# A change to a kernel

A Trainium2 kernel in Tile for eight cores. Each change is traced through the code before it is run; then its result is given, and at the end why.

## The inputs

From the reference program:

~~~python
kernel_name = 'mk_hybrid_d1_jaxref_r4_739cc8'
~~~

The reference program's inputs, by name, type and shape, before any split over the cores:

~~~text
L0_attn_a_x: bfloat16 [8, 512, 256]
L0_attn_a_attn_W: bfloat16 [256, 512]
L0_attn_a_attn_b: bfloat16 [512]
L0_attn_a_freq_W: bfloat16 [512, 64]
L0_attn_a_freq_b: bfloat16 [64]
L0_attn_a_out_W: bfloat16 [128, 256]
L0_attn_a_out_b: bfloat16 [256]
L0_attn_a_proj_W: bfloat16 [256, 256]
L0_attn_a_proj_b: bfloat16 [256]
L0_attn_a_identity: bfloat16 [256]
L0_attn_b_Wq: bfloat16 [256, 256]
L0_attn_b_Wk: bfloat16 [256, 256]
L0_attn_b_Wv: bfloat16 [256, 256]
L0_attn_b_Wo: bfloat16 [256, 256]
L0_attn_b_gamma: bfloat16 [16]
L0_attn_b_beta: bfloat16 [16]
L0_ffn_Wg: bfloat16 [256, 1024]
L0_ffn_bg: bfloat16 [1024]
L0_ffn_Wu: bfloat16 [256, 1024]
L0_ffn_bu: bfloat16 [1024]
L0_ffn_Wd: bfloat16 [1024, 256]
L0_ffn_bd: bfloat16 [256]
L0_ffn_Wq: bfloat16 [256, 512]
L0_ffn_keys: bfloat16 [4, 64, 2, 64]
L0_ffn_down_embed: bfloat16 [1024, 256]
L0_ffn_up_embed: bfloat16 [1024, 256]
~~~

## The kernel

This version passes the check below.

~~~python
import math
from concourse import mybir
import concourse.tile as tile
AF = mybir.ActivationFunctionType
ALU = mybir.AluOpType
AX = mybir.AxisListType
F32 = mybir.dt.float32
BF = mybir.dt.bfloat16
I32 = mybir.dt.int32
T, C, NF = 512, 256, 64
NG, GT = 2, 256
MAGIC = 12582912.0
INV2PI = 1.0 / (2.0 * math.pi)
TWOPI = 6.2831845
def input_shard_spec():
    return {"L0_attn_a_x": (("core_a", "core_b", "hbm"), None, None)}
def kernel(tc, ins, outs):
    nc = tc.nc
    out = outs[0]
    I = {k[3:]: v[:] for k, v in ins.items()}
    ve, ac, pe, po = nc.vector, nc.scalar, nc.tensor, nc.gpsimd
    from contextlib import ExitStack
    with ExitStack() as st:
        cst = st.enter_context(tc.tile_pool(name="cst", bufs=1))
        wk = st.enter_context(tc.tile_pool(name="wk", bufs=2))
        ps1 = st.enter_context(tc.psum_pool(name="ps1", bufs=4))
        ps2 = st.enter_context(tc.psum_pool(name="ps2", bufs=2))
        def one(name, shape=(128, 512), dt=F32):
            return ps1.tile(list(shape), dt, name=name, tag="one")
        def two(name, shape=(128, 2, 512), dt=F32):
            return ps2.tile(list(shape), dt, name=name, tag="two")
        x = cst.tile([128, 4, C], BF, name="x")
        nc.sync.dma_start(out=x[:], in_=I["attn_a_x"][0].rearrange("(c p) d -> p c d", p=128))
        attnW = cst.tile([128, 2, 512], BF, name="attnW")
        nc.sync.dma_start(out=attnW[:], in_=I["attn_a_attn_W"].rearrange("(k p) n -> p k n", p=128))
        fw = cst.tile([128, 4, NF], BF, name="fw")
        nc.sync.dma_start(out=fw[:], in_=I["attn_a_freq_W"].rearrange("(k p) n -> p k n", p=128))
        outW = cst.tile([128, C], BF, name="outW")
        nc.sync.dma_start(out=outW[:], in_=I["attn_a_out_W"])
        rows = cst.tile([32, 128], BF, name="rows")
        po.memset(rows[:], 0.0)
        ro = lambda a, n, src: nc.sync.dma_start(out=rows[a:a + n, :], in_=src)
        ro(0, 4, I["attn_a_attn_b"].rearrange("(m p) -> m p", p=128))
        ro(4, 8, I["ffn_bg"].rearrange("(m p) -> m p", p=128))
        ro(12, 8, I["ffn_bu"].rearrange("(m p) -> m p", p=128))
        ro(20, 2, I["attn_a_out_b"].rearrange("(m p) -> m p", p=128))
        ro(22, 2, I["attn_a_identity"].rearrange("(m p) -> m p", p=128))
        for r, nm in ((24, "attn_b_gamma"), (25, "attn_b_beta")):
            nc.sync.dma_start(
                out=rows[r:r + 1, :].rearrange("o (a f) -> o a f", f=16),
                in_=I[nm].rearrange("(o a f) -> o a f", o=1, a=1).broadcast_to([1, 8, 16]))
        zb = cst.tile([1, 2, 2, C], BF, name="zb")
        for c in range(2):
            nc.sync.dma_start(out=zb[:, 0, c, :], in_=I["attn_a_out_b"].rearrange("(o n) -> o n", o=1))
        biasl = cst.tile([128, 128], BF, name="biasl")
        po.memset(biasl[:], 0.0)
        fbr = cst.tile([1, 128], BF, name="fbr")
        for d in (0, 64):
            nc.sync.dma_start(out=fbr[:, d:d + 64], in_=I["attn_a_freq_b"].rearrange("(o n) -> o n", o=1))
        projW = cst.tile([128, 2, C], BF, name="projW")
        nc.sync.dma_start(out=projW[:], in_=I["attn_a_proj_W"].rearrange("(k p) n -> p k n", p=128))
        projb = cst.tile([128, C], BF, name="projb")
        nc.sync.dma_start(out=projb[:], in_=I["attn_a_proj_b"].partition_broadcast(128))
        Wq = cst.tile([128, 2, 512], BF, name="Wq")
        for k in range(2):
            for p in range(2):
                nc.sync.dma_start(
                    out=Wq[:, k, :].rearrange("q (h p n) -> q h p n", h=4, p=2)[:, :, p, :],
                    in_=I["ffn_Wq"][k * 128:(k + 1) * 128, p * 256:(p + 1) * 256].rearrange(
                        "q (h n) -> q h n", h=4))
        keys = cst.tile([128, 2, 128], BF, name="keys")
        nc.sync.dma_start(out=keys[:], in_=I["ffn_keys"].rearrange("(a h) k p n -> (h k) a (p n)", a=2))
        down = cst.tile([128, 8, C], BF, name="down")
        nc.sync.dma_start(out=down[:], in_=I["ffn_down_embed"].rearrange("(e p) d -> p e d", p=128))
        up = cst.tile([128, 8, C], BF, name="up")
        nc.sync.dma_start(out=up[:], in_=I["ffn_up_embed"].rearrange("(e p) d -> p e d", p=128))
        Wg = cst.tile([128, 2, 1024], BF, name="Wg")
        nc.sync.dma_start(out=Wg[:], in_=I["ffn_Wg"].rearrange("(k p) n -> p k n", p=128))
        Wu = cst.tile([128, 2, 1024], BF, name="Wu")
        nc.sync.dma_start(out=Wu[:], in_=I["ffn_Wu"].rearrange("(k p) n -> p k n", p=128))
        Wd = cst.tile([128, 8, C], BF, name="Wd")
        nc.sync.dma_start(out=Wd[:], in_=I["ffn_Wd"].rearrange("(e p) d -> p e d", p=128))
        bd = cst.tile([1, C], BF, name="bd")
        nc.sync.dma_start(out=bd[:], in_=I["ffn_bd"].rearrange("(o n) -> o n", o=1))
        bW = {}
        for nm in ("Wq", "Wk", "Wv", "Wo"):
            bW[nm] = cst.tile([128, 2, C], BF, name="b" + nm)
            nc.sync.dma_start(out=bW[nm][:], in_=I["attn_b_" + nm].rearrange("(k p) n -> p k n", p=128))
        idf = cst.tile([128, 128], F32, name="idf")
        po.memset(idf[:], 1.0)
        po.affine_select(out=idf[:], in_=idf[:], pattern=[[-1, 128]], compare_op=ALU.is_equal,
                         fill=0.0, base=0, channel_multiplier=1)
        ident = cst.tile([128, 128], BF, name="ident")
        po.tensor_copy(out=ident[:], in_=idf[:])
        triu = cst.tile([128, 128], BF, name="triu")
        po.memset(triu[:], 1.0)
        po.affine_select(out=triu[:], in_=triu[:], pattern=[[1, 128]], compare_op=ALU.is_ge,
                         fill=0.0, base=0, channel_multiplier=-1)
        ones1 = cst.tile([1, 128], BF, name="ones1")
        po.memset(ones1[:], 1.0)
        steps = cst.tile([128, 1024], BF, name="steps")
        po.memset(steps[:], 0.0)
        po.memset(steps[0:1, :], 1.0)
        po.memset(steps[32:33, :], 1.0)
        po.memset(steps[64:65, 0:512], 1.0)
        mhalf = cst.tile([128, 2], F32, name="mhalf")
        po.memset(mhalf[:], -0.5)
        magic = cst.tile([128, 1], F32, name="magic")
        po.memset(magic[:], MAGIC)
        pidx = cst.tile([128, 1], I32, name="pidx")
        po.iota(pidx[:], pattern=[[0, 1]], base=0, channel_multiplier=1)
        warm = cst.tile([128, 512], BF, name="warm")
        ve.memset(warm[:], 1.0)
        def warm_up(n):
            pj = one("warm")
            for _ in range(n):
                pe.matmul(pj[:], lhsT=warm[:, 0:128], rhs=warm[:], start=True, stop=True)
        warm_up(24)
        def transposes(dst, pieces, name, ev):
            n = len(pieces)
            pt = one("pt_" + name, (128, 1024), BF)
            for i, p in enumerate(pieces):
                pe.transpose(pt[:, i * 128:(i + 1) * 128], p, ident[:])
            ev(dst, pt[:, 0:n * 128])
        cpa = lambda d, s: ac.copy(d, s)
        cpv = lambda d, s: ve.tensor_copy(d, s)
        cols = cst.tile([128, 32], F32, name="cols")
        ptr = one("pt_rows", (128, 32), BF)
        pe.transpose(ptr[:], rows[:], ident[0:32, 0:32])
        ve.tensor_copy(cols[:], ptr[:])
        colb = cst.tile([128, 32], BF, name="colb")
        ve.tensor_copy(colb[:], ptr[:])
        fwd = cst.tile([128, 4, 2, NF], BF, name="fwd")
        for d in range(2):
            ve.tensor_scalar(fwd[:, :, d, :], fw[:], INV2PI, None, op0=ALU.mult)
        fwdf = fwd[:].rearrange("p k d n -> p k (d n)")
        outWT = cst.tile([128, 2, 128], BF, name="outWT")
        transposes(outWT[:].rearrange("p k n -> p (k n)"), [outW[:, 0:128], outW[:, 128:256]], "ow", cpv)
        zw = cst.tile([128, 512], BF, name="zw")
        ve.tensor_copy(zw[:, 0:C], outW[:])
        pm = one("pm", (128, 2, 128))
        for j, a in ((0, 2), (1, 0)):
            for k in range(2):
                pe.matmul(pm[:, j, :], lhsT=outWT[:, k, :], rhs=fwdf[:, a + k, :], start=k == 0, stop=k == 1)
        ve.tensor_copy(zw[:, C:], pm[:].rearrange("p a b -> p (a b)"))
        pc = one("pc", (1, 3, 128))
        for j, (a, col) in enumerate(((2, 20), (0, 20), (0, 22))):
            for k in range(2):
                pe.matmul(pc[:, j, :], lhsT=colb[:, col + k:col + k + 1], rhs=fwdf[:, a + k, :],
                          start=k == 0, stop=k == 1)
        for c in range(2):
            ve.tensor_copy(zb[:, 1, c, :], pc[:, 0:2, :].rearrange("p a b -> p (a b)"))
        ve.tensor_scalar(biasl[0:1, :], fbr[:], INV2PI, None, op0=ALU.mult)
        ve.memset(biasl[32:33, 64:128], 0.25)
        ve.tensor_copy(biasl[64:65, :], pc[:, 2, :])
        def layernorm_T(src, name):
            mv = wk.tile([128, 2, 2], F32, name="mv")
            for c in range(2):
                stt = wk.tile([128, 6], F32, name="bst")
                ve.bn_stats(stt[:], src[:, c, :])
                ve.bn_aggr(mv[:, c, :], stt[:])
            rs = wk.tile([128, 2], F32, name="rs")
            ve.tensor_scalar(rs[:], mv[:, :, 1], 1e-5, None, op0=ALU.add)
            po.tensor_tensor(rs[:], rs[:], mhalf[:], op=ALU.pow)
            nm = wk.tile([128, 2], F32, name="nm")
            ve.scalar_tensor_tensor(nm[:], mv[:, :, 0], -1.0, rs[:], op0=ALU.mult, op1=ALU.mult)
            h = wk.tile([128, 2, C], BF, name="h")
            for c in range(2):
                ac.activation(h[:, c, :], src[:, c, :], AF.Identity, scale=rs[:, c:c + 1], bias=nm[:, c:c + 1])
            pt = one("pt_h", (128, 2, GT), BF)
            for k in range(2):
                for c in range(2):
                    pe.transpose(pt[:, k, c * 128:(c + 1) * 128], h[:, c, k * 128:(k + 1) * 128], ident[:])
            hT = wk.tile([128, 2, GT], BF, name="hT")
            ac.copy(hT[:], pt[:])
            return hT
        qT = cst.tile([128, 2, T], BF, name="qT")
        vT = cst.tile([128, 2, T], BF, name="vT")
        xr = cst.tile([128, 4, C], F32, name="xr")
        for g in range(NG):
            gs = slice(g * GT, (g + 1) * GT)
            hT = layernorm_T(x[:, 2 * g:2 * g + 2, :], "a")
            pq = two("pq")
            for m in range(4):
                for k in range(2):
                    pe.matmul(pq[:, m // 2, (m % 2) * GT:(m % 2 + 1) * GT],
                              lhsT=attnW[:, k, m * 128:(m + 1) * 128], rhs=hT[:, k, :], start=k == 0, stop=k == 1)
            for m in range(4):
                dst = (qT if m < 2 else vT)[:, m % 2, gs]
                src = pq[:, m // 2, (m % 2) * GT:(m % 2 + 1) * GT]
                if m < 2:
                    ac.activation(dst, src, AF.Identity, bias=cols[:, m:m + 1])
                else:
                    ve.tensor_scalar(dst, src, cols[:, m:m + 1], None, op0=ALU.add)
            po.tensor_tensor(xr[:, 2 * g:2 * g + 2, :], x[:, 2 * g:2 * g + 2, :],
                             projb[:].unsqueeze(1).broadcast_to([128, 2, C]), op=ALU.add)
        hist = {}
        zt = {}
        def scan_b(i, g):
            zt[g] = z = two("z")
            for j in range(2 if i < 8 else 1):
                pe.matmul(z[:, j, :], lhsT=ones1[:], rhs=zb[:, j].rearrange("o c n -> o (c n)"), start=True,
                          stop=False, skip_group_check=True)
        def scan_f(i, g):
            n = 1 << i
            t0 = g * GT
            f = one("f", (128, GT))
            mm = [(f[:, :], biasl[:, :], steps[:, 512 - n + t0:512 - n + t0 + GT])]
            if i == 0:
                for k in range(2):
                    mm.append((f[:, :], fwdf[:, 2 + k, :], qT[:, k, t0:t0 + GT]))
                    lo = max(0, n - t0)
                    mm.append((f[:, lo:], fwdf[:, k, :], qT[:, k, t0 + lo - n:t0 + GT - n]))
            else:
                for c in range(4):
                    lo, hi = max(t0, c * 128 + n), min(t0 + GT, c * 128 + n + 128)
                    if lo < hi:
                        Pc, dc = hist[i - 1, c // 2]
                        mm.append((f[:, lo - t0:hi - t0], Pc[:, c % 2, 128:256],
                                   dc[:, c % 2, lo - n - c * 128:hi - n - c * 128]))
                Pc, dc = hist[i - 1, g]
                for c in range(2):
                    mm.append((f[:, c * 128:c * 128 + 128], Pc[:, c, 0:128], dc[:, c, :]))
            for j, (o, l, r) in enumerate(mm):
                pe.matmul(o, lhsT=l, rhs=r, start=j == 0, stop=j == len(mm) - 1, skip_group_check=True)
            km = wk.tile([128, GT], F32, name="km")
            ac.activation(km[:], f[:], AF.Identity, bias=magic[:, 0:1])
            rr = wk.tile([128, GT], F32, name="rr")
            ve.scalar_tensor_tensor(rr[:], km[:], MAGIC, f[:], op0=ALU.subtract, op1=ALU.subtract)
            sc = wk.tile([128, GT], BF, name="sc")
            ac.activation(sc[:], rr[:], AF.Sin, scale=-TWOPI)
            return sc
        def scan_z(i, g, sc):
            z = zt[g]
            for j in range(2 if i < 8 else 1):
                for c in range(2):
                    pe.matmul(z[:, j, c * C:(c + 1) * C], lhsT=sc[:, c * 128:(c + 1) * 128],
                              rhs=zw[:, j * C:(j + 1) * C], start=False, stop=True, skip_group_check=True)
            mx = wk.tile([128, 2], F32, name="mx")
            ve.tensor_reduce(mx[:], z[:, 0, :].rearrange("p (c n) -> p c n", c=2), axis=AX.X, op=ALU.max,
                             apply_absolute_value=True)
            r = wk.tile([128, 2], F32, name="r")
            ve.tensor_scalar(r[:], mx[:], 1e-6, None, op0=ALU.add)
            ve.reciprocal(r[:], r[:])
            if i < 8:
                Pn = wk.tile([128, 2, 256], BF, name="P%d" % g, bufs=3)
                ac.copy(Pn[:].rearrange("p c n -> p (c n)"), z[:, 1, :])
                dn = wk.tile([128, 2, 128], BF, name="dg%d" % g, bufs=3)
                ve.tensor_scalar(dn[:, 0, :], ident[:], r[:, 0:1], None, op0=ALU.mult)
                ac.activation(dn[:, 1, :], ident[:], AF.Copy, scale=r[:, 1:2])
                hist[i, g] = Pn, dn
            else:
                zT = one("zT", (128, 2, GT))
                for m in range(2):
                    pe.matmul(zT[:, m, :], lhsT=outW[:, m * 128:(m + 1) * 128], rhs=sc[:], start=True, stop=True)
                Y = wk.tile([128, 2, GT], BF, name="Y")
                for m in range(2):
                    ve.scalar_tensor_tensor(Y[:, m, :], zT[:, m, :], cols[:, 20 + m:21 + m],
                                            vT[:, m, g * GT:(g + 1) * GT], op0=ALU.add, op1=ALU.mult)
                pa = one("pa", (128, 2, C))
                for c in range(2):
                    for k in range(2):
                        pe.matmul(pa[:, c, :], lhsT=Y[:, k, c * 128:(c + 1) * 128], rhs=projW[:, k, :],
                                  start=k == 0, stop=k == 1)
                for c in range(2):
                    ve.scalar_tensor_tensor(xr[:, 2 * g + c, :], pa[:, c, :], r[:, c:c + 1],
                                            xr[:, 2 * g + c, :], op0=ALU.mult, op1=ALU.add)
        units = [(i, g) for i in range(9) for g in range(NG)]
        with tc.manual_schedule(engines={mybir.EngineType.PE}):
            scan_b(*units[0])
            sc_of = {units[0]: scan_f(*units[0])}
            scan_b(*units[1])
            sc_of[units[1]] = scan_f(*units[1])
            for k, u in enumerate(units):
                scan_z(*u, sc_of.pop(u))
                if 0 < k and k + 1 < len(units):
                    sc_of[units[k + 1]] = scan_f(*units[k + 1])
                if k + 2 < len(units):
                    scan_b(*units[k + 2])
        par = cst.tile([128, 2], F32, name="par")
        pari = cst.tile([128, 1], I32, name="pari")
        ve.tensor_scalar(pari[:], pidx[:], 16, None, op0=ALU.bitwise_and)
        ve.tensor_copy(par[:, 1:2], pari[:])
        ve.tensor_scalar(par[:, 1:2], par[:, 1:2], 1.0 / 16.0, None, op0=ALU.mult)
        ve.tensor_scalar(par[:, 0:1], par[:, 1:2], -1.0, 1.0, op0=ALU.mult, op1=ALU.add)
        gb = cst.tile([128, 2, 2], F32, name="gb")
        for e in range(2):
            ve.tensor_scalar(gb[:, e, :], cols[:, 24:26], par[:, e:e + 1], None, op0=ALU.mult)
        WqT = cst.tile([128, 4, 256], BF, name="WqT")
        transposes(WqT[:].rearrange("p h n -> p (h n)"),
                   [Wq[:, k, h * 128:(h + 1) * 128] for h in range(4) for k in range(2)], "wq", cpv)
        keysT = cst.tile([128, 256], BF, name="keysT")
        transposes(keysT[:], [keys[:, a, :] for a in range(2)], "ky", cpv)
        Wsim = cst.tile([128, 2, 512], BF, name="Wsim")
        for k in range(2):
            pws = two("pws")
            for p in range(2):
                for h in range(4):
                    pe.matmul(pws[:, p, h * 64:(h + 1) * 64],
                              lhsT=WqT[p * 64:(p + 1) * 64, h, k * 128:(k + 1) * 128],
                              rhs=keysT[p * 64:(p + 1) * 64, h * 64:(h + 1) * 64], start=True, stop=True)
            ve.tensor_copy(Wsim[:, k, :].rearrange("q (p n) -> q p n", p=2), pws[:, :, 0:256])
        downT = cst.tile([128, 2, 1024], BF, name="downT")
        for k in range(2):
            transposes(downT[:, k, :], [down[:, e, k * 128:(k + 1) * 128] for e in range(8)], "dn%d" % k, cpa)
        wqk = cst.tile([128, 2, 512], BF, name="wqk")
        wv = cst.tile([128, 2, C], BF, name="wv")
        wo = cst.tile([128, 2, C], BF, name="wo")
        for k in range(2):
            ks = slice(k * 128, (k + 1) * 128)
            pt = one("pt_qk%d" % k, (128, 1024), BF)
            for i, nm in enumerate(("Wq", "Wk", "Wv", "Wo")):
                for o in range(2):
                    pe.transpose(pt[:, (2 * i + o) * 128:(2 * i + o + 1) * 128], bW[nm][:, o, ks], ident[:])
            ac.copy(wv[:, k, :], pt[:, 512:768])
            ac.copy(wo[:, k, :], pt[:, 768:1024])
            mean = wk.tile([128, 32], F32, name="wmean")
            pt3 = pt[:, 0:512].rearrange("p (g f) -> p g f", f=16)
            ve.tensor_reduce(mean[:], pt3, axis=AX.X, op=ALU.add)
            ve.tensor_scalar(mean[:], mean[:], 1.0 / 16.0, None, op0=ALU.mult)
            ve.tensor_tensor(wqk[:, k, :].rearrange("p (g f) -> p g f", f=16), pt3,
                             mean[:].unsqueeze(2).broadcast_to([128, 32, 16]), op=ALU.subtract)
        def ffn(src, dst):
            hT = layernorm_T(src, "f")
            G = []
            dz = []
            for c in range(2):
                cs = slice(c * 128, (c + 1) * 128)
                sim = one("sim")
                for k in range(2):
                    pe.matmul(sim[:], lhsT=hT[:, k, cs], rhs=Wsim[:, k, :], start=k == 0, stop=k == 1)
                sim3 = sim[:].rearrange("p (b k) -> p b k", k=64)
                smx = wk.tile([128, 8], F32, name="smx")
                ve.tensor_reduce(smx[:], sim3, axis=AX.X, op=ALU.max, negate=True)
                e = wk.tile([128, 8, 64], F32, name="e")
                for b in range(8):
                    ac.activation(e[:, b, :], sim3[:, b, :], AF.Exp, bias=smx[:, b:b + 1])
                Es = []
                for h in range(4):
                    E = wk.tile([128, 16, 64], F32, name="E", bufs=6)
                    po.tensor_tensor(E[:], e[:, h, 0:16].unsqueeze(2).broadcast_to([128, 16, 64]),
                                     e[:, 4 + h, :].unsqueeze(1).broadcast_to([128, 16, 64]), op=ALU.mult)
                    Es.append(E)
                t8 = wk.tile([128, 8, 8], F32, name="t8")
                for b in range(8):
                    ve.max(t8[:, b, :], e[:, b, :])
                pr = wk.tile([128, 4, 8, 8], F32, name="pr")
                ve.tensor_tensor(pr[:], t8[:, 0:4, :].unsqueeze(3).broadcast_to([128, 4, 8, 8]),
                                 t8[:, 4:8, :].unsqueeze(2).broadcast_to([128, 4, 8, 8]), op=ALU.mult)
                p8 = wk.tile([128, 4, 8], F32, name="p8")
                for h in range(4):
                    ve.max(p8[:, h, :], pr[:, h, :, :].rearrange("p a b -> p (a b)"))
                Z = wk.tile([128, 4], F32, name="Z")
                ve.tensor_reduce(Z[:], p8[:], axis=AX.X, op=ALU.add)
                rz = wk.tile([128, 4], F32, name="rz")
                ve.reciprocal(rz[:], Z[:])
                d = wk.tile([128, 4, 128], BF, name="dz")
                for h in range(4):
                    po.tensor_scalar(d[:, h, :], ident[:], rz[:, h:h + 1], None, op0=ALU.mult)
                Gc = wk.tile([128, 4, 1024], BF, name="G", bufs=4)
                acc = wk.tile([128, 4], F32, name="acc")
                for h in range(4):
                    Eh = Es[h][:].rearrange("p a b -> p (a b)")
                    ve.scalar_tensor_tensor(Gc[:, h, :], Eh, p8[:, h, 7:8], Eh, op0=ALU.is_ge, op1=ALU.mult,
                                            accum_out=acc[:, h:h + 1])
                ve.tensor_tensor(acc[:], Z[:], acc[:], op=ALU.subtract)
                ve.tensor_tensor(Gc[:, :, 1023], Gc[:, :, 1023], acc[:], op=ALU.add)
                G.append(Gc)
                dz.append(d)
            act = wk.tile([128, 8, GT], BF, name="act")
            for m in range(8):
                pgu = one("pgu", (128, 2, GT))
                for j, W in enumerate((Wg, Wu)):
                    for k in range(2):
                        pe.matmul(pgu[:, j, :], lhsT=W[:, k, m * 128:(m + 1) * 128], rhs=hT[:, k, :],
                                  start=k == 0, stop=k == 1)
                sg = wk.tile([128, GT], BF, name="sg")
                ac.activation(sg[:], pgu[:, 0, :], AF.Silu, bias=cols[:, 4 + m:5 + m])
                ve.scalar_tensor_tensor(act[:, m, :], pgu[:, 1, :], cols[:, 12 + m:13 + m], sg[:],
                                        op0=ALU.add, op1=ALU.mult)
            A2 = wk.tile([128, 8, GT], BF, name="A2")
            for mp in range(4):
                pw = one("pw", (128, 2, GT))
                for j in range(2):
                    m = 2 * mp + j
                    for k in range(2):
                        pe.matmul(pw[:, j, :], lhsT=downT[:, k, m * 128:(m + 1) * 128], rhs=hT[:, k, :],
                                  start=k == 0, stop=k == 1)
                sw = wk.tile([128, 2, GT], F32, name="sw")
                ac.activation(sw[:], pw[:], AF.Silu)
                pg = one("pg", (128, 2, GT))
                for j in range(2):
                    m = 2 * mp + j
                    for c in range(2):
                        for h in range(4):
                            pe.matmul(pg[:, j, c * 128:(c + 1) * 128], lhsT=G[c][:, h, m * 128:(m + 1) * 128],
                                      rhs=dz[c][:, h, :], start=h == 0, stop=h == 3)
                ve.tensor_tensor(A2[:, 2 * mp:2 * mp + 2, :], pg[:], sw[:], op=ALU.mult)
            po_ = one("po", (128, 2, C))
            for c in range(2):
                cs = slice(c * 128, (c + 1) * 128)
                pe.matmul(po_[:, c, :], lhsT=ones1[:], rhs=bd[:], start=True, stop=False)
                for m in range(8):
                    pe.matmul(po_[:, c, :], lhsT=act[:, m, cs], rhs=Wd[:, m, :], start=False, stop=False)
                for m in range(8):
                    pe.matmul(po_[:, c, :], lhsT=A2[:, m, cs], rhs=up[:, m, :], start=False, stop=m == 7)
            ve.tensor_tensor(dst, po_[:], src, op=ALU.add)
        kT = cst.tile([128, 2, T], BF, name="kT")
        vx = cst.tile([128, 4, 16, 17], BF, name="vx")
        po.memset(vx[:, :, :, 16:17], 1.0)
        def attn_b(g, src, dst):
            hT = layernorm_T(src, "b")
            gs = slice(g * GT, (g + 1) * GT)
            ss = wk.tile([128, 2, 32], F32, name="ss")
            pqk = two("pqk")
            for c in range(2):
                cs = slice(c * 128, (c + 1) * 128)
                for k in range(2):
                    pe.matmul(pqk[:, c, :], lhsT=hT[:, k, cs], rhs=wqk[:, k, :], start=k == 0, stop=k == 1)
                pv = one("pv", (128, C))
                for k in range(2):
                    pe.matmul(pv[:], lhsT=hT[:, k, cs], rhs=wv[:, k, :], start=k == 0, stop=k == 1)
                ac.copy(vx[:, 2 * g + c, :, 0:16], pv[:].rearrange("p (h d) -> p h d", d=16))
                sq = wk.tile([128, 512], F32, name="sqn")
                ac.activation(sq[:], pqk[:, c, :], AF.Square)
                ve.tensor_reduce(ss[:, c, :], sq[:].rearrange("p (h f) -> p h f", f=16), axis=AX.X, op=ALU.add)
            v = wk.tile([128, 64], F32, name="nv")
            ve.tensor_scalar(v[:], ss[:].rearrange("p a b -> p (a b)"), 1.0 / 16.0, 1e-5, op0=ALU.mult, op1=ALU.add)
            y = wk.tile([128, 64], F32, name="ny")
            yi = wk.tile([128, 64], I32, name="nyi")
            ve.tensor_scalar(yi[:], v[:].bitcast(I32), 1, None, op0=ALU.arith_shift_right)
            ve.tensor_scalar(yi[:], yi[:], -1.0, float(0x5F3759DF), op0=ALU.mult, op1=ALU.add)
            ve.tensor_copy(y[:], yi[:].bitcast(F32))
            tq = wk.tile([128, 64], F32, name="ntq")
            for _ in range(3):
                ve.tensor_tensor(tq[:], y[:], y[:], op=ALU.mult)
                ve.scalar_tensor_tensor(tq[:], tq[:], -0.5, v[:], op0=ALU.mult, op1=ALU.mult)
                ve.scalar_tensor_tensor(y[:], tq[:], 1.5, y[:], op0=ALU.add, op1=ALU.mult)
            pT = one("pT", (128, 4, GT), BF)
            for c in range(2):
                qn = wk.tile([128, 512], BF, name="qn")
                ve.tensor_tensor(qn[:].rearrange("p (h f) -> p h f", f=16),
                                 pqk[:, c, :].rearrange("p (h f) -> p h f", f=16),
                                 y[:, c * 32:(c + 1) * 32].unsqueeze(2).broadcast_to([128, 32, 16]), op=ALU.mult)
                for j in range(4):
                    pe.transpose(pT[:, j, c * 128:(c + 1) * 128], qn[:, j * 128:(j + 1) * 128], ident[:])
            qE = []
            for e in range(2):
                q = wk.tile([128, 2, GT], BF, name="q%d" % e)
                ve.tensor_scalar(q[:], pT[:, 0:2, :], gb[:, e, 0:1], gb[:, e, 1:2], op0=ALU.mult, op1=ALU.add)
                qE.append(q)
            ac.activation(kT[:, :, gs], pT[:, 2:4, :], AF.Identity, scale=cols[:, 24:25], bias=cols[:, 25:26])
            nsc = 2 * g + 2
            blk = {}
            off = 0
            for s in range(nsc):
                w = GT if s < 2 * g + 1 else 128
                blk[s] = (off, w)
                off += w
            pav = [one("pav%d" % c, (128, 16, 17)) for c in range(2)]
            hb = 2 if g == 0 else 1
            for h0 in range(0, 16, hb):
                psc = two("psc")
                S = wk.tile([128, 2, 512], BF, name="S", bufs=4)
                for hh in range(hb):
                    hd = h0 + hh
                    j, m, e = hd // 8, (hd % 8) // 2, hd % 2
                    for s in range(nsc):
                        o, w = blk[s]
                        bank, bo = (hh, o) if hb == 2 else (o // 512, o % 512)
                        pe.matmul(psc[:, bank, bo:bo + w],
                                  lhsT=kT[32 * m:32 * m + 32, j, s * 128:(s + 1) * 128],
                                  rhs=qE[e][32 * m:32 * m + 32, j, GT - w:GT], start=True, stop=True,
                                  tile_position=(32 * m, 0))
                if hb == 2:
                    ac.activation(S[:, :, 0:384], psc[:, :, 0:384], AF.Square, scale=0.25)
                    dvw = S[:, :, :].rearrange("p b (s t) -> p b s t", t=256)[:, :, :, 0:128]
                    ve.tensor_tensor(dvw, dvw, triu[:].unsqueeze(1).unsqueeze(1).broadcast_to([128, 2, 2, 128]),
                                     op=ALU.mult)
                else:
                    Sf, pf = S[:].rearrange("p a b -> p (a b)"), psc[:].rearrange("p a b -> p (a b)")
                    ac.activation(Sf[:, 0:896], pf[:, 0:896], AF.Square, scale=0.25)
                    dvw = S[:, 1, :].rearrange("p (s t) -> p s t", t=256)[:, :, 0:128]
                    ve.tensor_tensor(dvw, dvw, triu[:].unsqueeze(1).broadcast_to([128, 2, 128]), op=ALU.mult)
                for hh in range(hb):
                    hd = h0 + hh
                    for c in range(2):
                        tcn = 2 * g + c
                        for s in range(tcn + 1):
                            o, w = blk[s]
                            bank, bo = (hh, o) if hb == 2 else (o // 512, o % 512)
                            t_in = c * 128 - (GT - w)
                            pe.matmul(pav[c][:, hd, :], lhsT=S[:, bank, bo + t_in:bo + t_in + 128],
                                      rhs=vx[:, s, hd, :], start=s == 0, stop=s == tcn)
            yb = wk.tile([128, 2, C], BF, name="yb")
            pyT = one("pyT", (128, 2, GT), BF)
            for c in range(2):
                rd = wk.tile([128, 16], F32, name="rd")
                ve.tensor_scalar(rd[:], pav[c][:, :, 16], 1e-5, None, op0=ALU.add)
                ve.reciprocal(rd[:], rd[:])
                ve.tensor_tensor(yb[:, c, :].rearrange("p (h d) -> p h d", d=16), pav[c][:, :, 0:16],
                                 rd[:].unsqueeze(2).broadcast_to([128, 16, 16]), op=ALU.mult)
                for k in range(2):
                    pe.transpose(pyT[:, k, c * 128:(c + 1) * 128], yb[:, c, k * 128:(k + 1) * 128], ident[:])
            yT = wk.tile([128, 2, GT], BF, name="yT")
            ac.copy(yT[:], pyT[:])
            pob = one("pob", (128, 2, C))
            for c in range(2):
                for k in range(2):
                    pe.matmul(pob[:, c, :], lhsT=yT[:, k, c * 128:(c + 1) * 128], rhs=wo[:, k, :],
                              start=k == 0, stop=k == 1)
            ve.tensor_tensor(dst, pob[:], src, op=ALU.add)
        res = [cst.tile([128, 2, C], BF, name="res%d" % g) for g in range(NG)]
        for g in range(NG):
            ffn(xr[:, 2 * g:2 * g + 2, :], xr[:, 2 * g:2 * g + 2, :])
        for g in range(NG):
            attn_b(g, xr[:, 2 * g:2 * g + 2, :], xr[:, 2 * g:2 * g + 2, :])
        for g in range(NG):
            ffn(xr[:, 2 * g:2 * g + 2, :], res[g][:])
        every = [wk.tile([128, 8, 2, C], BF, name="every%d" % g, tag="G", bufs=4) for g in range(NG)]
        for g in range(NG):
            with tc.collective(replica_groups=[list(range(8))], shared_outs=[every[g][:]], sems=1) as cc:
                (recv,) = cc.sems
                cc.remote_dma_broadcast_einops(every[g][:], res[g][:], remote_sem=recv, repeat="R p c d -> S p R c d")
                cc.wait_inc(recv, 16, acquire=[every[g][:]])
            for r in range(8):
                nc.sync.dma_start(
                    out=out[r, g * GT:(g + 1) * GT, :].rearrange("(c p) d -> p c d", p=128),
                    in_=every[g][:, r, :, :])
~~~

## The check

Each version is built for the chip and then run in the instruction-level simulator with its race detector on. The run must end, and the outputs must be finite and agree with the reference within bounds. A version can fail by a data race, a semaphore race, a deadlock, NaN or inf, wrong values, a read of memory that it has not written, or a refusal by the build. The simulator fills memory that was never written with NaN and refuses most reads of bytes that still belong to an earlier tile. Tile gives a tile its slot at its first write; tiles of one tag take their slots in the order in which the code first writes them, while other ready work may be reordered; a deadlock over slots is found when the kernel is built.

## Change 1, to the kernel above

~~~diff
--- before.py
+++ after.py
@@ -23,12 +23,10 @@
     with ExitStack() as st:
         cst = st.enter_context(tc.tile_pool(name="cst", bufs=1))
         wk = st.enter_context(tc.tile_pool(name="wk", bufs=2))
-        ps1 = st.enter_context(tc.psum_pool(name="ps1", bufs=4))
-        ps2 = st.enter_context(tc.psum_pool(name="ps2", bufs=2))
-        def one(name, shape=(128, 512), dt=F32):
-            return ps1.tile(list(shape), dt, name=name, tag="one")
-        def two(name, shape=(128, 2, 512), dt=F32):
-            return ps2.tile(list(shape), dt, name=name, tag="two")
+        psA = ExitStack()
+        ps = psA.enter_context(tc.psum_pool(name="psA", bufs=2))
+        def mis(name, shape=(128, 512), dt=F32):
+            return ps.tile(list(shape), dt, name=name, tag="m")
         x = cst.tile([128, 4, C], BF, name="x")
         nc.sync.dma_start(out=x[:], in_=I["attn_a_x"][0].rearrange("(c p) d -> p c d", p=128))
         attnW = cst.tile([128, 2, 512], BF, name="attnW")
@@ -99,10 +97,10 @@
         ones1 = cst.tile([1, 128], BF, name="ones1")
         po.memset(ones1[:], 1.0)
         steps = cst.tile([128, 1024], BF, name="steps")
-        po.memset(steps[:], 0.0)
-        po.memset(steps[0:1, :], 1.0)
-        po.memset(steps[32:33, :], 1.0)
-        po.memset(steps[64:65, 0:512], 1.0)
+        ve.memset(steps[:], 0.0)
+        ve.memset(steps[0:1, :], 1.0)
+        ve.memset(steps[32:33, :], 1.0)
+        ve.memset(steps[64:65, 0:512], 1.0)
         mhalf = cst.tile([128, 2], F32, name="mhalf")
         po.memset(mhalf[:], -0.5)
         magic = cst.tile([128, 1], F32, name="magic")
@@ -112,48 +110,17 @@
         warm = cst.tile([128, 512], BF, name="warm")
         ve.memset(warm[:], 1.0)
         def warm_up(n):
-            pj = one("warm")
+            pj = mis("warm")
             for _ in range(n):
                 pe.matmul(pj[:], lhsT=warm[:, 0:128], rhs=warm[:], start=True, stop=True)
-        warm_up(24)
-        def transposes(dst, pieces, name, ev):
-            n = len(pieces)
-            pt = one("pt_" + name, (128, 1024), BF)
-            for i, p in enumerate(pieces):
-                pe.transpose(pt[:, i * 128:(i + 1) * 128], p, ident[:])
-            ev(dst, pt[:, 0:n * 128])
-        cpa = lambda d, s: ac.copy(d, s)
-        cpv = lambda d, s: ve.tensor_copy(d, s)
+        warm_up(12)
         cols = cst.tile([128, 32], F32, name="cols")
-        ptr = one("pt_rows", (128, 32), BF)
+        ptr = mis("pt_rows", (128, 32), BF)
         pe.transpose(ptr[:], rows[:], ident[0:32, 0:32])
         ve.tensor_copy(cols[:], ptr[:])
         colb = cst.tile([128, 32], BF, name="colb")
         ve.tensor_copy(colb[:], ptr[:])
-        fwd = cst.tile([128, 4, 2, NF], BF, name="fwd")
-        for d in range(2):
-            ve.tensor_scalar(fwd[:, :, d, :], fw[:], INV2PI, None, op0=ALU.mult)
-        fwdf = fwd[:].rearrange("p k d n -> p k (d n)")
-        outWT = cst.tile([128, 2, 128], BF, name="outWT")
-        transposes(outWT[:].rearrange("p k n -> p (k n)"), [outW[:, 0:128], outW[:, 128:256]], "ow", cpv)
-        zw = cst.tile([128, 512], BF, name="zw")
-        ve.tensor_copy(zw[:, 0:C], outW[:])
-        pm = one("pm", (128, 2, 128))
-        for j, a in ((0, 2), (1, 0)):
-            for k in range(2):
-                pe.matmul(pm[:, j, :], lhsT=outWT[:, k, :], rhs=fwdf[:, a + k, :], start=k == 0, stop=k == 1)
-        ve.tensor_copy(zw[:, C:], pm[:].rearrange("p a b -> p (a b)"))
-        pc = one("pc", (1, 3, 128))
-        for j, (a, col) in enumerate(((2, 20), (0, 20), (0, 22))):
-            for k in range(2):
-                pe.matmul(pc[:, j, :], lhsT=colb[:, col + k:col + k + 1], rhs=fwdf[:, a + k, :],
-                          start=k == 0, stop=k == 1)
-        for c in range(2):
-            ve.tensor_copy(zb[:, 1, c, :], pc[:, 0:2, :].rearrange("p a b -> p (a b)"))
-        ve.tensor_scalar(biasl[0:1, :], fbr[:], INV2PI, None, op0=ALU.mult)
-        ve.memset(biasl[32:33, 64:128], 0.25)
-        ve.tensor_copy(biasl[64:65, :], pc[:, 2, :])
-        def layernorm_T(src, name):
+        def layernorm_T(src, palloc):
             mv = wk.tile([128, 2, 2], F32, name="mv")
             for c in range(2):
                 stt = wk.tile([128, 6], F32, name="bst")
@@ -167,7 +134,7 @@
             h = wk.tile([128, 2, C], BF, name="h")
             for c in range(2):
                 ac.activation(h[:, c, :], src[:, c, :], AF.Identity, scale=rs[:, c:c + 1], bias=nm[:, c:c + 1])
-            pt = one("pt_h", (128, 2, GT), BF)
+            pt = palloc("pt_h", (128, 2, GT), BF)
             for k in range(2):
                 for c in range(2):
                     pe.transpose(pt[:, k, c * 128:(c + 1) * 128], h[:, c, k * 128:(k + 1) * 128], ident[:])
@@ -179,32 +146,67 @@
         xr = cst.tile([128, 4, C], F32, name="xr")
         for g in range(NG):
             gs = slice(g * GT, (g + 1) * GT)
-            hT = layernorm_T(x[:, 2 * g:2 * g + 2, :], "a")
-            pq = two("pq")
+            hT = layernorm_T(x[:, 2 * g:2 * g + 2, :], mis)
+            pq = [mis("pq0", (128, 2, GT)), mis("pq1", (128, 2, GT))]
             for m in range(4):
                 for k in range(2):
-                    pe.matmul(pq[:, m // 2, (m % 2) * GT:(m % 2 + 1) * GT],
+                    pe.matmul(pq[m // 2][:, m % 2, :],
                               lhsT=attnW[:, k, m * 128:(m + 1) * 128], rhs=hT[:, k, :], start=k == 0, stop=k == 1)
             for m in range(4):
                 dst = (qT if m < 2 else vT)[:, m % 2, gs]
-                src = pq[:, m // 2, (m % 2) * GT:(m % 2 + 1) * GT]
+                src = pq[m // 2][:, m % 2, :]
                 if m < 2:
                     ac.activation(dst, src, AF.Identity, bias=cols[:, m:m + 1])
                 else:
                     ve.tensor_scalar(dst, src, cols[:, m:m + 1], None, op0=ALU.add)
+        def transposes(dst, pieces, name, ev):
+            n = len(pieces)
+            pt = mis("pt_" + name, (128, 1024), BF)
+            for i, p in enumerate(pieces):
+                pe.transpose(pt[:, i * 128:(i + 1) * 128], p, ident[:])
+            ev(dst, pt[:, 0:n * 128])
+        cpa = lambda d, s: ac.copy(d, s)
+        cpv = lambda d, s: ve.tensor_copy(d, s)
+        fwd = cst.tile([128, 4, 2, NF], BF, name="fwd")
+        for d in range(2):
+            ve.tensor_scalar(fwd[:, :, d, :], fw[:], INV2PI, None, op0=ALU.mult)
+        fwdf = fwd[:].rearrange("p k d n -> p k (d n)")
+        outWT = cst.tile([128, 2, 128], BF, name="outWT")
+        transposes(outWT[:].rearrange("p k n -> p (k n)"), [outW[:, 0:128], outW[:, 128:256]], "ow", cpv)
+        zw = cst.tile([128, 512], BF, name="zw")
+        ve.tensor_copy(zw[:, 0:C], outW[:])
+        pm = mis("pm", (128, 2, 128))
+        for j, a in ((0, 2), (1, 0)):
+            for k in range(2):
+                pe.matmul(pm[:, j, :], lhsT=outWT[:, k, :], rhs=fwdf[:, a + k, :], start=k == 0, stop=k == 1)
+        ve.tensor_copy(zw[:, C:], pm[:].rearrange("p a b -> p (a b)"))
+        pc = mis("pc", (1, 3, 128))
+        for j, (a, col) in enumerate(((2, 20), (0, 20), (0, 22))):
+            for k in range(2):
+                pe.matmul(pc[:, j, :], lhsT=colb[:, col + k:col + k + 1], rhs=fwdf[:, a + k, :],
+                          start=k == 0, stop=k == 1)
+        for c in range(2):
+            ve.tensor_copy(zb[:, 1, c, :], pc[:, 0:2, :].rearrange("p a b -> p (a b)"))
+        ve.tensor_scalar(biasl[0:1, :], fbr[:], INV2PI, None, op0=ALU.mult)
+        ve.memset(biasl[32:33, 64:128], 0.25)
+        ve.tensor_copy(biasl[64:65, :], pc[:, 2, :])
+        for g in range(NG):
             po.tensor_tensor(xr[:, 2 * g:2 * g + 2, :], x[:, 2 * g:2 * g + 2, :],
                              projb[:].unsqueeze(1).broadcast_to([128, 2, C]), op=ALU.add)
         hist = {}
         zt = {}
         def scan_b(i, g):
-            zt[g] = z = two("z")
-            for j in range(2 if i < 8 else 1):
-                pe.matmul(z[:, j, :], lhsT=ones1[:], rhs=zb[:, j].rearrange("o c n -> o (c n)"), start=True,
+            z = [ps.tile([128, 512], F32, name="z", tag="z")]
+            if i < 8:
+                z.append(ps.tile([128, 512], F32, name="zP", tag="P"))
+            zt[g] = z
+            for j in range(len(z)):
+                pe.matmul(z[j][:], lhsT=ones1[:], rhs=zb[:, j].rearrange("o c n -> o (c n)"), start=True,
                           stop=False, skip_group_check=True)
         def scan_f(i, g):
             n = 1 << i
             t0 = g * GT
-            f = one("f", (128, GT))
+            f = ps.tile([128, GT], F32, name="f", tag="f")
             mm = [(f[:, :], biasl[:, :], steps[:, 512 - n + t0:512 - n + t0 + GT])]
             if i == 0:
                 for k in range(2):
@@ -234,30 +236,30 @@
             z = zt[g]
             for j in range(2 if i < 8 else 1):
                 for c in range(2):
-                    pe.matmul(z[:, j, c * C:(c + 1) * C], lhsT=sc[:, c * 128:(c + 1) * 128],
+                    pe.matmul(z[j][:, c * C:(c + 1) * C], lhsT=sc[:, c * 128:(c + 1) * 128],
                               rhs=zw[:, j * C:(j + 1) * C], start=False, stop=True, skip_group_check=True)
             mx = wk.tile([128, 2], F32, name="mx")
-            ve.tensor_reduce(mx[:], z[:, 0, :].rearrange("p (c n) -> p c n", c=2), axis=AX.X, op=ALU.max,
+            ve.tensor_reduce(mx[:], z[0][:].rearrange("p (c n) -> p c n", c=2), axis=AX.X, op=ALU.max,
                              apply_absolute_value=True)
             r = wk.tile([128, 2], F32, name="r")
             ve.tensor_scalar(r[:], mx[:], 1e-6, None, op0=ALU.add)
             ve.reciprocal(r[:], r[:])
             if i < 8:
                 Pn = wk.tile([128, 2, 256], BF, name="P%d" % g, bufs=3)
-                ac.copy(Pn[:].rearrange("p c n -> p (c n)"), z[:, 1, :])
+                ac.copy(Pn[:].rearrange("p c n -> p (c n)"), z[1][:])
                 dn = wk.tile([128, 2, 128], BF, name="dg%d" % g, bufs=3)
                 ve.tensor_scalar(dn[:, 0, :], ident[:], r[:, 0:1], None, op0=ALU.mult)
                 ac.activation(dn[:, 1, :], ident[:], AF.Copy, scale=r[:, 1:2])
                 hist[i, g] = Pn, dn
             else:
-                zT = one("zT", (128, 2, GT))
+                zT = mis("zT", (128, 2, GT))
                 for m in range(2):
                     pe.matmul(zT[:, m, :], lhsT=outW[:, m * 128:(m + 1) * 128], rhs=sc[:], start=True, stop=True)
                 Y = wk.tile([128, 2, GT], BF, name="Y")
                 for m in range(2):
                     ve.scalar_tensor_tensor(Y[:, m, :], zT[:, m, :], cols[:, 20 + m:21 + m],
                                             vT[:, m, g * GT:(g + 1) * GT], op0=ALU.add, op1=ALU.mult)
-                pa = one("pa", (128, 2, C))
+                pa = mis("pa", (128, 2, C))
                 for c in range(2):
                     for k in range(2):
                         pe.matmul(pa[:, c, :], lhsT=Y[:, k, c * 128:(c + 1) * 128], rhs=projW[:, k, :],
@@ -265,6 +267,10 @@
                 for c in range(2):
                     ve.scalar_tensor_tensor(xr[:, 2 * g + c, :], pa[:, c, :], r[:, c:c + 1],
                                             xr[:, 2 * g + c, :], op0=ALU.mult, op1=ALU.add)
+        junk = mis("junk")
+        def fill(n):
+            for _ in range(n):
+                pe.matmul(junk[:], lhsT=warm[:, 0:128], rhs=warm[:], start=True, stop=True)
         units = [(i, g) for i in range(9) for g in range(NG)]
         with tc.manual_schedule(engines={mybir.EngineType.PE}):
             scan_b(*units[0])
@@ -276,6 +282,7 @@
                 if 0 < k and k + 1 < len(units):
                     sc_of[units[k + 1]] = scan_f(*units[k + 1])
                 if k + 2 < len(units):
+                    fill(2)
                     scan_b(*units[k + 2])
         par = cst.tile([128, 2], F32, name="par")
         pari = cst.tile([128, 1], I32, name="pari")
@@ -293,7 +300,7 @@
         transposes(keysT[:], [keys[:, a, :] for a in range(2)], "ky", cpv)
         Wsim = cst.tile([128, 2, 512], BF, name="Wsim")
         for k in range(2):
-            pws = two("pws")
+            pws = mis("pws", (128, 2, 256))
             for p in range(2):
                 for h in range(4):
                     pe.matmul(pws[:, p, h * 64:(h + 1) * 64],
@@ -308,7 +315,7 @@
         wo = cst.tile([128, 2, C], BF, name="wo")
         for k in range(2):
             ks = slice(k * 128, (k + 1) * 128)
-            pt = one("pt_qk%d" % k, (128, 1024), BF)
+            pt = mis("pt_qk%d" % k, (128, 1024), BF)
             for i, nm in enumerate(("Wq", "Wk", "Wv", "Wo")):
                 for o in range(2):
                     pe.transpose(pt[:, (2 * i + o) * 128:(2 * i + o + 1) * 128], bW[nm][:, o, ks], ident[:])
@@ -320,8 +327,15 @@
             ve.tensor_scalar(mean[:], mean[:], 1.0 / 16.0, None, op0=ALU.mult)
             ve.tensor_tensor(wqk[:, k, :].rearrange("p (g f) -> p g f", f=16), pt3,
                              mean[:].unsqueeze(2).broadcast_to([128, 32, 16]), op=ALU.subtract)
+        psA.close()
+        ps1 = st.enter_context(tc.psum_pool(name="ps1", bufs=4, reuse_waits="tile"))
+        ps2 = st.enter_context(tc.psum_pool(name="ps2", bufs=2, reuse_waits="tile"))
+        def one(name, shape=(128, 512), dt=F32):
+            return ps1.tile(list(shape), dt, name=name, tag="one")
+        def two(name, shape=(128, 2, 512), dt=F32):
+            return ps2.tile(list(shape), dt, name=name, tag="two")
         def ffn(src, dst):
-            hT = layernorm_T(src, "f")
+            hT = layernorm_T(src, one)
             G = []
             dz = []
             for c in range(2):
@@ -409,7 +423,7 @@
         vx = cst.tile([128, 4, 16, 17], BF, name="vx")
         po.memset(vx[:, :, :, 16:17], 1.0)
         def attn_b(g, src, dst):
-            hT = layernorm_T(src, "b")
+            hT = layernorm_T(src, one)
             gs = slice(g * GT, (g + 1) * GT)
             ss = wk.tile([128, 2, 32], F32, name="ss")
             pqk = two("pqk")
~~~

### Trace

1. Hunks in order.
   - Pools: `ps1` (4 banks) and `ps2` (2×2 banks) are replaced at the start by `psA`, bufs=2, with tags m, z, P, f.
   - `steps` memsets move from `po` to `ve`.
   - `warm_up(12)` uses tag m. The weight preparation (`fwd`, `outWT`, `zw`, `pm`, `pc`, `zb`, `biasl`) moves below the q/v projection, and `layernorm_T` takes `palloc`.
   - `pq` becomes two one-bank tiles. The `xr` add gets its own loop.
   - `z` becomes a list of tiles under tags z and P; `f` gets its own tag; `zT` and `pa` use m.
   - New `junk` tile and `fill(2)` inside the manual schedule.
   - `pws` goes from `two("pws")`, (128,2,512), to `mis("pws", (128, 2, 256))`. `pt_qk` uses m.
   - `psA.close()`, then `ps1`/`ps2` open with `reuse_waits="tile"`; `ffn` and `attn_b` pass `one`.

2. Bank total. Tag m: the largest tile is (128,512) F32 = 2048 bytes, or (128,1024) BF = 2048; `pws` is 2·256·4 = 2048. Each is one bank, times 2. z and P are 2048 bytes, 2 each. f is 1024 bytes, padded to a bank, 2. The sum is 8 banks of 8. After the close, 4 + 2·2 = 8. It fits, with nothing to spare, and no `ps` tile is asked for after `psA.close()`: the later code calls `one` and `two` only, and `transposes` is last called for "dn1". What `reuse_waits="tile"` does is not printed; no verdict rests on it.

3. Does moving the preparation read anything before it is written? `fwdf`, `zw`, `zb[:,1]` and `biasl` are first read in `scan_b`/`scan_f`, all below the moved block. `cols` is still written before the `pq` evacuations, and `colb` before `pc`. `xr` is first read at i=8. The order holds. `ve.memset(steps[32:33, :], 1.0)` starts at partition 32, in SBUF and on VectorE, as the existing `ve.memset(biasl[32:33, ...])` does; `steps` values are unchanged.

4. Tag m with two slots, by hand. First writes run: warm, pt_rows, pt_h, pq0, pq1, pt_h, pq0, pq1, pt_ow, pm, pc, junk, zT, pa, zT, pa, pt_wq, and so on. pt_h is freed by `ac.copy(hT[:], pt[:])` before pq0's first matmul can run, so pq0 and pq1 can both live. The second pt_h needs a free slot: pq0's is freed by the `ac.activation` into `qT`, which needs only pq0's matmuls and `cols`. No cycle there.

5. Can `junk` wedge the scan? It is first written at k=0 and last at k=15 (`k + 2 < len(units)` with 18 units). One m slot is held meanwhile. No other m tile is written until zT at k=16, which takes pc's slot, since pc was read by the `zb` and `biasl` copies. pa takes junk's slot after the last fill, which stands earlier on PE. zT of k=17 takes zT's old slot after `Y`. pt_wq follows pa in tag order. No wait points backwards.

6. Tags z, P, f. Units 0 and 1 take both z and both P slots. At k=0, `scan_z(0)`, two fills, then `scan_b(2)` waits for the `tensor_reduce` of z0 and `ac.copy` of P0; both follow matmuls already issued. At k=1, `scan_f(2)` takes f0's slot, read by `km` and `rr`. At k=14, `scan_b(16)` has i=8, so `len(z)` is 1, and `scan_z(16)` touches only `z[0]`. The index is in range. The accumulation is sound: `start=True` opens each bank once, then `start=False` adds; f is alone in its bank.

7. `pq`: each tile holds two groups in one bank, m=0 finished (k=0,1) before m=1's start clears bits. No group is open across the clear, and both use K=128 rows.

8. `pws`. For k=0:
   `lhsT=WqT[p * 64:(p + 1) * 64, h, ...]`, `rhs=keysT[p * 64:(p + 1) * 64, ...]`, output `pws[:, p, h * 64:(h + 1) * 64]`. With p=0 the operands sit on partitions 0–63, so the matmul uses rows 0–63 of the array; with p=1 they sit on 64–127, so rows 64–127. Formerly p=0 wrote bytes 0–1023 of bank 0 of the tile, and p=1 began at byte 2048, in bank 1. Now p=0 writes bytes 0–1023 and p=1 writes bytes 1024–2047 of the one bank. The output covers all 128 partitions, so every quadrant is shared.

9. Is anything between the p=0 and p=1 writes? Eight matmuls go out in a run: p=0 h=0..3, then p=1 h=0..3, all on PE. p=0 h=3 and p=1 h=0 are in disjoint row groups. The Trainium skill (TensorE) says such row-tiled matmuls run concurrently, starting about 4 ns apart; in-order start and end do not keep them from overlapping. The PSUM page says different row tiles may not access one PSUM bank at the same time, that software must order them, and that doing so raises `PSUM_COLLISION` even at disjoint columns. Tile leaves two TensorE instructions in queue order only, which is not enough across row tiles. No semaphore or other engine's instruction stands between them.

10. Could the start flags matter as well? Each matmul is `start=True, stop=True` without accumulation, so cleared bits lose nothing; the fault is the simultaneous bank access. The later row-tiled scores in `attn_b` keep one m per `psc` tile (hd = h0 and h0+1 share m for even h0) and are untouched.

11. Weighing. The `pws` conflict appears in both trips of k, whatever the schedule of other engines, and comes before `ffn`. Slots, order and `junk` closed without fault; the unseen pool option is a small residue. Forecast: the race detector reports a PSUM bank conflict between the p=0 and p=1 matmuls of `pws`.

Verdict before the run: it fails with a data race (chance of passing: 10 in 100).

### Result

The version failed with a data race.

~~~text
concourse.bass_interp.WorkerRaceCondition: Worker process crashed during simulation: 1 (exit code 1), 2 (exit code 1), 3 (exit code 1), 4 (exit code 1), 5 (exit code 1), 6 (exit code 1), 7 (exit code 1), 8 (exit code 1)
Worker 1 raised bass_rust.PsumBankConflict: PSUM bank conflict (core 0): PE WRITE(pws_919) and the earlier PE WRITE(pws_919) both use PSUM bank 0, partitions 0-31, and nothing orders them: the earlier instruction is PE instruction #604 and engine PE is only synchronized with PE instructions through #596. PSUM collision: two Tensor Engine matmuls from different row tiles (stationary operands at SBUF partitions 0 and 64, tiling mode 64x128) write the same PSUM bank quadrant (partitions 0-127 and 0-127) without ordering. The PE array runs different row tiles of one tiling mode concurrently; on tr [cut]
Prior Instruction I-923 :  PE Matmult out=[dt.float32@pws_919_set+192:[[512, 128], [1, 64]]] in=[dt.bfloat16@keysT_913_set+192:[[256, 64], [1, 64]], dt.bfloat16@WqT_902_set+768:[[1024, 64], [1, 128]]] start_tensor_calc=True stop_tensor_calc=True tile_size=(64, 128) tile_position=(0, 0) ldweights=False  layer=timed_kernel
Current Instruction I-924 :  PE Matmult out=[dt.float32@pws_919_set+256:[[512, 128], [1, 64]]] in=[dt.bfloat16@keysT_913_set+16384:[[256, 64], [1, 64]], dt.bfloat16@WqT_902_set+65536:[[1024, 64], [1, 128]]] start_tensor_calc=True stop_tensor_calc=True tile_size=(64, 128) tile_position=(64, 0) ldweights=False  layer=timed_kernel
Prior Instruction Traceback:
File "kernel.py", line 306, in kernel
pe.matmul(pws[:, p, h * 64:(h + 1) * 64],
Current Instruction Traceback:
File "kernel.py", line 306, in tile_own_312cec67
~~~

## Trying a fix

Steps 8 and 9 found this: I-923 and I-924 are p=0, h=3 and p=1, h=0 of `pws_919`, offsets 192 and 256, row tiles (0, 0) and (64, 0), in bank 0. The repair is to give each p its own bank within tag m.

~~~diff
--- before.py
+++ after.py
@@ -301,11 +301,12 @@
         Wsim = cst.tile([128, 2, 512], BF, name="Wsim")
         for k in range(2):
-            pws = mis("pws", (128, 2, 256))
+            pws = [mis("pws0", (128, 256)), mis("pws1", (128, 256))]
             for p in range(2):
                 for h in range(4):
-                    pe.matmul(pws[:, p, h * 64:(h + 1) * 64],
+                    pe.matmul(pws[p][:, h * 64:(h + 1) * 64],
                               lhsT=WqT[p * 64:(p + 1) * 64, h, k * 128:(k + 1) * 128],
                               rhs=keysT[p * 64:(p + 1) * 64, h * 64:(h + 1) * 64], start=True, stop=True)
-            ve.tensor_copy(Wsim[:, k, :].rearrange("q (p n) -> q p n", p=2), pws[:, :, 0:256])
+            for p in range(2):
+                ve.tensor_copy(Wsim[:, k, p * 256:(p + 1) * 256], pws[p][:])
         downT = cst.tile([128, 2, 1024], BF, name="downT")
         for k in range(2):
~~~

Two live tiles never share a bank, so the two row tiles write apart; reuse at k=1 waits for a VectorE copy that followed the earlier matmuls. Tag m has exactly two slots, both free once `pt_wq` and `pt_ky` are copied out, and the total stays at 8 banks. The copies fill the same columns of `Wsim`. The main risk is a later fault that this one hid, above all behind `reuse_waits="tile"` in the new pools. Chance of passing: 82 in 100.

The patched version passed the check.

The pass confirms that a separate PSUM tile for each p keeps the two row tiles in different banks, so that they need no order between them, and that tag m holds both with two slots. It cures the fault. Each trip of k now fills both m slots and needs two copies in place of one; the rest of the change stays. The single run proves no hunk alone, and the patched version was not run on a chip.

## Why change 1 failed

The rule is in the PSUM page: different row tiles may not access one bank at the same time, and software has to order them. Two matmuls on PE get queue order only. Before the change, `two("pws")` with its (128, 2, 512) shape gave each p its own bank.

The page measured error 1004 at four or more fp32 columns per matmul. These have 64, so a chip can be expected to raise the error too; this kernel was not run on one.

The trace in hindsight. Steps 8 and 9 decided it: they derived the shared bank and the exact pair that the message prints.

One attribution in step 9 is too wide: "raises `PSUM_COLLISION` even at disjoint columns". The PSUM page states disjoint columns for pairs of different engines. For two row tiles it states one bank × quadrant and at least four columns. The conclusion stands. Step 3 also misplaces two first reads: `zw` is first read in `scan_z`, and `fwdf` by the `pm` matmuls inside the moved block. Both still come after the writes, so the order it asserts holds.

The bank sums (8 before the close, 8 after), the tag m order and the last fill at k=15 recount correctly. The patched version, which keeps `junk`, the pools and the moved preparation, passes and so settles the slot doubts and the `reuse_waits="tile"` residue for the simulator only.

To carry over. When a PSUM tile is shrunk so that separate parts share a bank, check the start partitions of the operands of every matmul writing it: matmuls from different row tiles of one tiling mode that write one bank × quadrant need their own banks (as separate PSUM tiles give, or the (128, 2, 512) tile did), or a real wait or an explicit drain between them, because TensorE queue order does not separate them.
